# A change to a kernel

A Trainium2 kernel in Tile for eight cores. Each change is traced through the code before it is run; then its result is given, and at the end why.

## The inputs

From the reference program:

~~~python
kernel_name = 'mk_decoder_postln_d1_seqx_r8_69216d'
~~~

The reference program's inputs, by name, type and shape, before any split over the cores:

~~~text
x: bfloat16 [2, 256, 256]
ctx_2048: bfloat16 [2, 512, 256]
L0_attn_W_q: bfloat16 [256, 256]
L0_attn_W_kv: bfloat16 [256, 256]
L0_attn_W_o: bfloat16 [256, 256]
L0_xattn_wq: bfloat16 [256, 2048]
L0_xattn_wk: bfloat16 [256, 512]
L0_xattn_wv: bfloat16 [256, 512]
L0_xattn_wo: bfloat16 [2048, 256]
L0_xattn_wk_ctx: bfloat16 [256, 512]
L0_xattn_wv_ctx: bfloat16 [256, 512]
L0_xattn_q_norm_w: bfloat16 [128]
L0_xattn_k_norm_w: bfloat16 [128]
L0_ffn_w_gate: bfloat16 [1024, 256]
L0_ffn_w_up: bfloat16 [1024, 256]
L0_ffn_w_down: bfloat16 [256, 1024]
~~~

## The kernel

This version passes the check below.

~~~python
import numpy as np
import ml_dtypes
from concourse import mybir
import concourse.bass as bass
BF = mybir.dt.bfloat16
F32 = mybir.dt.float32
U16 = mybir.dt.uint16
I32 = mybir.dt.int32
AF = mybir.ActivationFunctionType
ALU = mybir.AluOpType
AX = mybir.AxisListType
GROUPS = [list(range(8))]
NEG = -1.0e30
SAFE = 60.0
def input_shard_spec():
    g = ("core_a", "core_b")
    r = ("core_a", "core_b", "hbm")
    return {
        "x": ("hbm", None, None),
        "ctx_2048": ("hbm", None, None),
        "L0_xattn_wq": (None, g),
        "L0_xattn_wk": (None, g),
        "L0_xattn_wv": (None, g),
        "L0_xattn_wk_ctx": (None, g),
        "L0_xattn_wv_ctx": (None, g),
        "L0_xattn_wo": (g, None),
        "L0_ffn_w_gate": (r, None),
        "L0_ffn_w_up": (r, None),
        "L0_ffn_w_down": (None, r),
    }
def _tables():
    n = np.arange(16)
    ang = 2 * np.pi * np.outer(np.arange(8), n) / 16
    cos, sin, alt = np.cos(ang), np.sin(ang), (-1.0) ** n
    ua = np.sqrt(2) / 4 * cos
    ua[0] = 0.25
    ub = -np.sqrt(2) / 4 * sin
    ub[0] = alt / 4
    g1 = cos / 16
    g2 = -cos / 16
    g2[0] = alt / 16
    g3 = -sin / 16
    ft = np.zeros((128, 192))
    gd = np.zeros((2, 128, 128))
    bo = np.zeros((128, 128))
    for h in range(8):
        c = slice(16 * h, 16 * h + 16)
        fa = slice(8 * h, 8 * h + 8)
        fb = slice(64 + 8 * h, 72 + 8 * h)
        ft[c, fa] = ua.T
        ft[c, fb] = ub.T
        ft[c, 128 + 8 * h:136 + 8 * h] = ua.T
        gd[0, fa, c], gd[0, fb, c] = g1, g2
        gd[1, fa, c], gd[1, fb, c] = g3, g3
        for u in (fa, fb):
            for w in (fa, fb):
                bo[u, w] = 1
    ident = np.eye(128)
    ones = np.ones((128, 128))
    tri = np.triu(ones)
    c1 = np.concatenate([ident, ft], 1)
    cen = np.eye(256) - 1.0 / 256
    cen = cen.reshape(2, 128, 256).transpose(1, 0, 2).reshape(128, 512)
    c1b = np.concatenate([tri, ones, bo, gd[0].T, gd[1].T], 1)
    inv = 1.0 / 10000.0 ** (np.arange(0, 128, 2) / 128)
    fr = np.outer(inv, np.arange(256))
    cs = np.concatenate([np.cos(fr)] * 2, 0)
    sn = np.concatenate([np.sin(fr), -np.sin(fr)], 0)
    i = np.arange(128)
    maskT = np.where(i[:, None] > i[None, :], NEG, 0.0)
    perm = np.roll(ident, 64, axis=0)
    blk = np.zeros((128, 128))
    for q in range(128):
        blk[(q % 4) * 32 + q // 4, q] = 1
    c2 = np.concatenate([cs, sn, maskT, maskT.T, 0.25 * ident, perm, blk], 1)
    bf = ml_dtypes.bfloat16
    return c1.astype(bf), c1b.astype(bf), cen.astype(bf), c2.astype(bf)
def _quant(nc, pool, x, o, nr, mfrac, maxn, tag, spread, eng=None, am=None):
    v = nc.vector
    eng = eng or v
    kk = 1.5 * 2.0 ** 7 * 2.0 ** -mfrac
    lim = maxn / 4
    P, w = x.shape
    mk = lambda s, nm: pool.tile(s, BF, name=f"{nm}{tag}")
    cb = lambda z: z.rearrange("p (r c b) -> p r c b", r=nr, b=4)
    bc = lambda z: z.rearrange("p (r b c) -> p r b c", r=nr, b=4)
    blocks = lambda z: cb(z).rearrange("p r c b -> p r b c") if spread else bc(z)
    if am is None:
        am = mk([P, nr, 4], "am")
        first = lambda lo=0, hi=nr: v.tensor_reduce(out=am[:, lo:hi], in_=blocks(x)[:, lo:hi], axis=AX.X, op=ALU.max, apply_absolute_value=True)
    else:
        first = None
    pw, iv, xn, ex, t = mk([P, nr, 4], "pw"), mk([P, nr, 4], "iv"), mk([P, w], "xn"), mk([P, w], "ex"), mk([P, w], "tq")
    def scaled(dst, src, z, dst_spread):
        if spread:
            return eng.tensor_tensor(out=cb(dst), in0=cb(src), in1=z[:].unsqueeze(2).broadcast_to([P, nr, 32, 4]), op=ALU.mult)
        d = cb(dst).rearrange("p r c b -> p r b c") if dst_spread else bc(dst)
        return eng.tensor_tensor(out=d, in0=bc(src), in1=z[:].unsqueeze(3).broadcast_to([P, nr, 4, 32]), op=ALU.mult)
    u = lambda z: z[:].bitcast(U16)
    return dict(
        am=first,
        pw=lambda: v.tensor_scalar(out=u(pw), in0=u(am), scalar1=0x7F80, scalar2=None, op0=ALU.bitwise_and),
        iv=lambda: v.tensor_scalar(out=u(iv), in0=u(pw), scalar1=-1.0, scalar2=float(0x7F00), op0=ALU.mult, op1=ALU.add),
        xn=lambda: scaled(xn[:], x, iv, False),
        cl=lambda: v.tensor_scalar(out=xn[:], in0=xn[:], scalar1=lim, scalar2=-lim, op0=ALU.min, op1=ALU.max),
        mk=lambda: v.tensor_scalar(out=u(ex), in0=u(xn), scalar1=0x7F80, scalar2=None, op0=ALU.bitwise_and),
        mx=lambda: v.tensor_scalar(out=ex[:], in0=ex[:], scalar1=0.25, scalar2=kk, op0=ALU.max, op1=ALU.mult),
        ad=lambda: v.tensor_tensor(out=t[:], in0=xn[:], in1=ex[:], op=ALU.add),
        sb=lambda: v.tensor_tensor(out=t[:], in0=t[:], in1=ex[:], op=ALU.subtract),
        ou=lambda: scaled(o, t[:], pw, True),
    )
def kernel(tc, ins, outs):
    nc = tc.nc
    out = outs[0]
    d1, d1b, dc, d2 = (nc.inline_tensor(t, name=f"tab{i}") for i, t in enumerate(_tables()))
    V, S, G, T = nc.vector, nc.scalar, nc.gpsimd, nc.tensor
    ET = mybir.EngineType
    ORDERED = {ET.PE, ET.Activation, ET.DVE}
    I = ins
    with tc.sbuf_pool(name="sb", bufs=1) as sb, tc.sbuf_pool(name="rot", bufs=3) as rot, \
            tc.psum_pool(name="pa", bufs=4) as pa, tc.psum_pool(name="pc", bufs=2) as pcl, tc.psum_pool(name="psc", bufs=2) as psc:
        def st(shape, dt, name):
            return sb.tile(shape, dt, name=name)
        def A(shape, dt, name):
            return pa.tile(shape, dt, name=name, tag="a")
        def C(shape, dt, name):
            return pcl.tile(shape, dt, name=name, tag="c")
        def Q(shape, dt, name):
            return psc.tile(shape, dt, name=name, tag="s")
        def load(eng, shape, src, name):
            t = st(shape, BF, name)
            eng.dma_start(out=t[:], in_=src)
            return t
        kp = lambda ap: ap.rearrange("(k p) d -> p k d", p=128)
        S.preload_act_table_set("natural_log_exp_and_others")
        x_nat = load(nc.sync, [128, 2, 256], kp(I["x"][0]), "x_nat")
        c1 = load(nc.scalar, [128, 320], d1[:, :], "c1")
        wq0 = load(nc.sync, [128, 2, 256], kp(I["L0_attn_W_q"][:, :]), "wq0")
        wkv0 = load(nc.scalar, [128, 2, 256], kp(I["L0_attn_W_kv"][:, :]), "wkv0")
        c1b = load(nc.sync, [128, 640], d1b[:, :], "c1b")
        wo0 = load(nc.gpsimd, [128, 2, 256], kp(I["L0_attn_W_o"][:, :]), "wo0")
        cen = load(nc.sync, [128, 512], dc[:, :], "cen")
        wffn = st([128, 768], BF, "wffn")
        nc.sync.dma_start(out=wffn[:, 0:256], in_=I["L0_ffn_w_gate"][:, :])
        nc.sync.dma_start(out=wffn[:, 256:512], in_=I["L0_ffn_w_up"][:, :])
        ctx = load(nc.gpsimd, [128, 4, 256], kp(I["ctx_2048"][0]), "ctx")
        nc.sync.dma_start(out=wffn[:, 512:768].rearrange("p (k c) -> p k c", k=2), in_=kp(I["L0_ffn_w_down"][:, :]))
        wkvc = st([128, 2, 256], BF, "wkvc")
        nc.sync.dma_start(out=wkvc[:, :, 0:128], in_=kp(I["L0_xattn_wk_ctx"][:, :]))
        nw = st([1, 2, 128], BF, "nw")
        nc.sync.dma_start(out=nw[:, 0, :], in_=I["L0_xattn_q_norm_w"][:].partition_broadcast(1))
        nc.sync.dma_start(out=nw[:, 1, :], in_=I["L0_xattn_k_norm_w"][:].partition_broadcast(1))
        wq = load(nc.gpsimd, [128, 2, 512], kp(I["L0_xattn_wq"][:, :]), "wq")
        c2 = load(nc.sync, [128, 1152], d2[:, :], "c2")
        nc.sync.dma_start(out=wkvc[:, :, 128:256], in_=kp(I["L0_xattn_wv_ctx"][:, :]))
        wkv = st([128, 2, 256], BF, "wkv")
        nc.sync.dma_start(out=wkv[:, :, 0:128], in_=kp(I["L0_xattn_wk"][:, :]))
        nc.sync.dma_start(out=wkv[:, :, 128:256], in_=kp(I["L0_xattn_wv"][:, :]))
        wo = load(nc.sync, [128, 4, 256], kp(I["L0_xattn_wo"][:, :]), "wo")
        ident = c1[:, 0:128]
        ft = c1[:, 128:320]
        tri = c1b[:, 0:128]
        ones = c1b[:, 128:256]
        bones = c1b[:, 256:384]
        gm = (c1b[:, 384:512], c1b[:, 512:640])
        cenv = cen[:].rearrange("p (k c) -> p k c", k=2)
        cosT = c2[:, 0:256]
        sinT = c2[:, 256:512]
        maskT = c2[:, 512:640]
        mask = c2[:, 640:768]
        qident = c2[:, 768:896]
        perm = c2[:, 896:1024]
        blk = c2[:, 1024:1152]
        eps5 = st([128, 1], F32, "eps5")
        V.memset(eps5[:], 1e-5)
        eps6 = st([128, 1], F32, "eps6")
        V.memset(eps6[:], 1e-6)
        va = st([128, 6, 129], BF, "va")
        V.memset(va[:, :, 128:129], 1.0)
        def rsqrt(dst, src, tag, bias=None, scale=1.0, mid=F32):
            l = rot.tile(list(dst.shape), mid, name=f"ln{tag}")
            if bias is None:
                S.activation(out=l[:], in_=src, func=AF.Ln, scale=scale)
            else:
                S.activation(out=l[:], in_=src, func=AF.Ln, bias=bias[0:dst.shape[0], :], scale=scale)
            return S.activation(out=dst, in_=l[:], func=AF.Exp, scale=-0.5)
        tok = lambda t: slice(t * 128, (t + 1) * 128)
        front = tc.manual_schedule(engines=ORDERED)
        front.__enter__()
        xT_p = A([128, 2, 256], BF, "xT_p")
        for k in range(2):
            for t in range(2):
                T.transpose(xT_p[:, k, tok(t)], x_nat[:, t, k * 128:(k + 1) * 128], ident)
        xT = st([128, 2, 256], BF, "xT")
        V.tensor_copy(out=xT[:], in_=xT_p[:])
        wpq = st([128, 2, 256], BF, "wpq")
        wq_p = A([128, 2, 256], F32, "wpq_p")
        for m in range(2):
            for k in range(2):
                T.matmul(wq_p[:, m, k * 128:(k + 1) * 128], lhsT=wq0[:, k, m * 128:(m + 1) * 128], rhs=ft[:, 0:128], start=True, stop=True)
        S.copy(out=wpq[:], in_=wq_p[:])
        wpk = st([128, 2, 384], BF, "wpk")
        for m in range(2):
            w_p = A([128, 384], F32, "wpk_p")
            for k in range(2):
                T.matmul(w_p[:, k * 192:(k + 1) * 192], lhsT=wkv0[:, k, m * 128:(m + 1) * 128], rhs=ft, start=True, stop=True)
            V.tensor_copy(out=wpk[:, m, :], in_=w_p[:])
        kvh = st([128, 2, 2, 192], BF, "kvh")
        ssk = st([128, 2, 2, 8], F32, "ssk")
        rsk1 = st([128, 2, 2, 8], F32, "rsk1")
        rsT = st([128, 2, 256], BF, "rsT")
        q1T = st([128, 2, 2, 128], BF, "q1T")
        prod = st([128, 2, 2, 2, 128], BF, "prod")
        q1_p, kv_p, ssT_p = [], [], []
        def s1_q(t):
            p = A([128, 2, 128], F32, "q1_p")
            q1_p.append(p)
            for o in range(2):
                for k in range(2):
                    T.matmul(p[:, o, :], lhsT=wpq[:, k, o * 128:(o + 1) * 128], rhs=xT[:, k, tok(t)], start=k == 0, stop=k == 1)
        def s1_kv(t):
            p = A([128, 2, 192], F32, "kv1_p")
            kv_p.append(p)
            for k in range(2):
                T.matmul(p[:], lhsT=xT[:, k, tok(t)], rhs=wpk[:, k, :], start=k == 0, stop=k == 1)
        def s1_sqT(t):
            sqT = rot.tile([128, 256], BF, name="sqT")
            S.activation(out=sqT[:], in_=q1_p[t][:].rearrange("p o t -> p (o t)"), func=AF.Square)
            ss = Q([128, 256], F32, "ssT_p")
            ssT_p.append(ss)
            T.matmul(ss[:], lhsT=bones, rhs=sqT[:], start=True, stop=True)
        def s1_sqk(t):
            sq = rot.tile([128, 2, 128], F32, name="sq")
            S.activation(out=sq[:], in_=kv_p[t][:, :, 0:128], func=AF.Square)
            s1_sqs[t] = sq
        s1_sqs = {}
        def s1_red(t):
            V.tensor_reduce(out=ssk[:, t], in_=s1_sqs[t][:].rearrange("p k (a h c) -> p k h a c", a=2, h=8), axis=AX.XY, op=ALU.add)
        def s1_rsk(t):
            rsqrt(rsk1[:, t], ssk[:, t], "s1")
        def s1_rsT(t):
            rsqrt(rsT[:, t], ssT_p[t][:], "qT")
        def s1_norm(t):
            for k in range(2):
                V.tensor_tensor(out=kvh[:, t, k].rearrange("p (a h c) -> p a h c", a=3, h=8),
                                in0=kv_p[t][:, k].rearrange("p (a h c) -> p a h c", a=3, h=8),
                                in1=rsk1[:, t, k].unsqueeze(1).unsqueeze(3).broadcast_to([128, 3, 8, 8]), op=ALU.mult)
        def s1_qn(t):
            V.tensor_tensor(out=q1T[:, t], in0=q1_p[t][:], in1=rsT[:, t].rearrange("p (o t) -> p o t", o=2), op=ALU.mult)
        def s1_scan(t):
            kc = Q([128, 2, 2, 128], F32, "kc_p")
            for j in range(2):
                for k in range(2):
                    c = slice(j * 64, j * 64 + 128)
                    if t == 0:
                        T.matmul(kc[:, j, k, :], lhsT=kvh[:, 0, k, c], rhs=tri, start=True, stop=True)
                    else:
                        T.matmul(kc[:, j, k, :], lhsT=kvh[:, 0, k, c], rhs=ones, start=True, stop=False)
                        T.matmul(kc[:, j, k, :], lhsT=kvh[:, 1, k, c], rhs=tri, start=False, stop=True)
            kcs[t] = kc
        kcs = {}
        def s1_prod(t):
            V.tensor_tensor(out=prod[:, t], in0=kcs[t][:], in1=q1T[:, t].unsqueeze(1).broadcast_to([128, 2, 2, 128]), op=ALU.mult)
        x1T = st([128, 2, 256], BF, "x1T")
        mm = st([128, 2, 2, 256], BF, "mm")
        xc_p = {}
        def s1_res(t):
            p = A([128, 2, 128], F32, "xc_p")
            xc_p[t] = p
            for o in range(2):
                for k in range(2):
                    T.matmul(p[:, o, :], lhsT=cenv[:, k, o * 128:(o + 1) * 128], rhs=xT[:, k, tok(t)], start=(o == 0 and k == 0), stop=False)
        def s1_out(t):
            p = xc_p[t]
            for o in range(2):
                for j in range(2):
                    for k in range(2):
                        T.matmul(p[:, o, :], lhsT=mm[:, j, k, o * 128:(o + 1) * 128], rhs=prod[:, t, j, k, :], start=False, stop=(o == 1 and j == 1 and k == 1))
        def s1_var1(t):
            p = xc_p[t]
            sq = rot.tile([128, 2, 128], BF, name="sqx")
            S.activation(out=sq[:], in_=p[:], func=AF.Square)
            rstd1[t] = sq
        def s1_var2(t):
            sq = rstd1[t]
            v = Q([128, 128], F32, "var_p")
            for o in range(2):
                T.matmul(v[:], lhsT=ones, rhs=sq[:, o, :], start=o == 0, stop=o == 1)
            rstd = rot.tile([128, 128], F32, name="rstd1")
            rsqrt(rstd[:], v[:], "x1", bias=eps5, scale=1.0 / 256)
            rstd1[t] = rstd
        rstd1 = {}
        def s1_apply(t):
            p, rstd = xc_p[t], rstd1[t]
            V.tensor_tensor(out=x1T[:, :, tok(t)], in0=p[:], in1=rstd[:].unsqueeze(1).broadcast_to([128, 2, 128]), op=ALU.mult)
        woT = st([128, 2, 256], BF, "woT")
        def mix1():
            woT_p = C([128, 2, 256], F32, "woT_p")
            for k in range(2):
                for o in range(2):
                    T.matmul(woT_p[:, k, :], lhsT=wo0[:, o, k * 128:(k + 1) * 128], rhs=cenv[:, o, :], start=o == 0, stop=o == 1)
            S.copy(out=woT[:], in_=woT_p[:])
        mps = []
        def mix2():
            for j in range(2):
                m_p = C([128, 2, 256], F32, "mm_p")
                mps.append(m_p)
                for k in range(2):
                    T.matmul(m_p[:, k, :], lhsT=gm[j], rhs=woT[:, k, :], start=True, stop=True)
        def mix3():
            for j in range(2):
                S.copy(out=mm[:, j], in_=mps[j][:])
        kT = st([128, 768], BF, "kT")
        rsk = st([128, 2], F32, "rsk")
        cT = st([128, 2, 512], BF, "cT")
        def ctx_T():
            for k in range(2):
                cp = C([128, 512], BF, "cT_p")
                for t in range(4):
                    T.transpose(cp[:, tok(t)], ctx[:, t, k * 128:(k + 1) * 128], ident)
                cps[k] = cp
        cps = {}
        def ctx_Tc(k):
            V.tensor_copy(out=cT[:, k, :], in_=cps[k][:])
        wcol = st([128, 3], F32, "wcol")
        tabs = st([128, 4, 256], BF, "tabs")
        def norm_tables():
            wc = C([128, 2], F32, "wc_p")
            for j in range(2):
                T.matmul(wc[:, j:j + 1], lhsT=nw[0:1, j, :], rhs=ident[0:1, 0:1], start=True, stop=True)
            V.tensor_copy(out=wcol[:, 0:2], in_=wc[:])
            V.tensor_scalar(out=wcol[:, 2:3], in0=wc[:, 0:1], scalar1=float(128.0 ** -0.5), scalar2=None, op0=ALU.mult)
        def rope_tables():
            for j, w in enumerate((2, 1)):
                G.tensor_scalar(out=tabs[:, 2 * j], in0=cosT, scalar1=wcol[:, w:w + 1], scalar2=1.0, op0=ALU.mult, op1=ALU.mult)
                G.tensor_scalar(out=tabs[:, 2 * j + 1], in0=sinT, scalar1=wcol[:, w:w + 1], scalar2=1.0, op0=ALU.mult, op1=ALU.mult)
        cx = {}
        def ctx_k1a():
            p = C([128, 512], F32, "ck_p")
            for k in range(2):
                T.matmul(p[:], lhsT=wkvc[:, k, 0:128], rhs=cT[:, k, :], start=k == 0, stop=k == 1)
            cx["p"] = p
        def ctx_k1b():
            p = cx["p"]
            sq = st([128, 512], BF, "sqc")
            S.activation(out=sq[:], in_=p[:], func=AF.Square)
            cx.update(p=p, sq=sq)
        def ctx_k2():
            sq = cx["sq"]
            ps = Q([128, 512], F32, "cs_p")
            T.matmul(ps[:], lhsT=ones, rhs=sq[:], start=True, stop=True)
            cx.update(ps=ps)
        def ctx_ln():
            cx["ln"] = st([128, 512], F32, "lnc")
            S.activation(out=cx["ln"][:], in_=cx["ps"][:], func=AF.Ln, bias=eps6[:], scale=1.0 / 128)
        def ctx_exp():
            cx["rs"] = st([128, 512], BF, "rsc")
            S.activation(out=cx["rs"][:], in_=cx["ln"][:], func=AF.Exp, scale=-0.5)
        def ctx_kT():
            V.scalar_tensor_tensor(out=kT[:, 0:512], in0=cx["p"][:], scalar=wcol[:, 1:2], in1=cx["rs"][:], op0=ALU.mult, op1=ALU.mult)
        def ctx_v():
            pv = C([128, 4, 128], F32, "cv_p")
            for t in range(4):
                for k in range(2):
                    T.matmul(pv[:, t, :], lhsT=cT[:, k, tok(t)], rhs=wkvc[:, k, 128:256], start=k == 0, stop=k == 1)
            cx["pv"] = pv
        def ctx_vc():
            V.tensor_copy(out=va[:, 0:4, 0:128], in_=cx["pv"][:])
        flag = st([1, 1], I32, "flag")
        def bound_flag():
            wm = st([1, 2], F32, "wm")
            V.tensor_reduce(out=wm[:], in_=nw[:], axis=AX.X, op=ALU.max, apply_absolute_value=True)
            bound = st([1, 1], F32, "bound")
            V.tensor_tensor(out=bound[:], in0=wm[:, 0:1], in1=wm[:, 1:2], op=ALU.mult)
            V.tensor_scalar(out=flag[:], in0=bound[:], scalar1=float(128.0 ** 0.5), scalar2=SAFE, op0=ALU.mult, op1=ALU.is_gt)
        qT = st([128, 2, 4, 128], BF, "qT")
        oT = st([128, 4, 256], BF, "oT")
        qp, kvp, sqs, rsq, tabq = {}, {}, {}, {}, {}
        bc4 = lambda z: z.unsqueeze(1).broadcast_to([128, 4, 128])
        def proj_q(t):
            p = A([128, 4, 128], F32, "q_p")
            qp[t] = p
            for h in range(4):
                for k in range(2):
                    T.matmul(p[:, h, :], lhsT=wq[:, k, h * 128:(h + 1) * 128], rhs=x1T[:, k, tok(t)], start=k == 0, stop=k == 1)
        def proj_kv(t):
            r = A([128, 4, 128], F32, "kv_p")
            kvp[t] = r
            for k in range(2):
                T.matmul(r[:, 0, :], lhsT=wkv[:, k, 0:128], rhs=x1T[:, k, tok(t)], start=k == 0, stop=k == 1)
            for k in range(2):
                T.matmul(r[:, 1, :], lhsT=x1T[:, k, tok(t)], rhs=wkv[:, k, 128:256], start=k == 0, stop=k == 1)
        def proj_sq(t):
            sq = rot.tile([128, 4, 128], BF, name="sqq")
            S.activation(out=sq[:], in_=qp[t][:], func=AF.Square)
            sk = rot.tile([128, 128], BF, name="sqk")
            S.activation(out=sk[:], in_=kvp[t][:, 0, :], func=AF.Square)
            sqs[t] = (sq, sk)
        def proj_ssq(t):
            ss = (Q if t == 0 else C)([128, 4, 128], F32, "ssq_p")
            T.matmul(ss[:], lhsT=ones, rhs=sqs[t][0][:], start=True, stop=True)
            rsq[t] = ss
        def proj_rs(t):
            rs = rot.tile([128, 512], BF, name="rsq")
            rsqrt(rs[:], rsq[t][:].rearrange("p h t -> p (h t)"), "q", bias=eps6, scale=1.0 / 128)
            rsq[t] = rs
        def proj_rope(t):
            ta = rot.tile([128, 4, 128], BF, name="ta")
            tb = rot.tile([128, 4, 128], BF, name="tb")
            V.tensor_tensor(out=ta[:], in0=qp[t][:], in1=bc4(tabs[:, 0, tok(t)]), op=ALU.mult)
            V.tensor_tensor(out=tb[:], in0=qp[t][:], in1=bc4(tabs[:, 1, tok(t)]), op=ALU.mult)
            tabq[t] = (ta, tb)
        def rope_pe(t):
            ta, tb = tabq[t]
            acc = C([128, 4, 128], F32, "acc_p")
            T.matmul(acc[:], lhsT=ident, rhs=ta[:], start=True, stop=False)
            T.matmul(acc[:], lhsT=perm, rhs=tb[:], start=False, stop=True)
            tabq[t] = acc
        def proj_k(t):
            r = kvp[t]
            ka = rot.tile([128, 128], BF, name="ka")
            kb = rot.tile([128, 128], BF, name="kb")
            V.tensor_tensor(out=ka[:], in0=r[:, 0, :], in1=tabs[:, 2, tok(t)], op=ALU.mult)
            V.tensor_tensor(out=kb[:], in0=r[:, 0, :], in1=tabs[:, 3, tok(t)], op=ALU.mult)
            kab[t] = (ka, kb)
        kab = {}
        def k_pe(t):
            r = kvp[t]
            ka, kb = kab[t]
            T.matmul(r[:, 2, :], lhsT=ident, rhs=ka[:], start=True, stop=False)
            T.matmul(r[:, 2, :], lhsT=perm, rhs=kb[:], start=False, stop=True)
            T.matmul(r[:, 3, 0:1], lhsT=sqs[t][1][:], rhs=ones[:, 0:1], start=True, stop=True)
        def proj_qT(t):
            V.tensor_tensor(out=qT[:, t], in0=tabq[t][:], in1=rsq[t][:].rearrange("p (h t) -> p h t", h=4), op=ALU.mult)
        def proj_kT(t):
            if t == 0:
                S.copy(out=kT[:, 512:640], in_=kvp[t][:, 2, :])
            else:
                V.tensor_copy(out=kT[:, 640:768], in_=kvp[t][:, 2, :])
        def proj_v(t):
            V.tensor_copy(out=va[:, 4 + t, 0:128], in_=kvp[t][:, 1, :])
        def proj_rsk(t):
            rsqrt(rsk[:, t:t + 1], kvp[t][:, 3, 0:1], "k", bias=eps6, scale=1.0 / 128)
        pT = [st([128, 5 + t, 4, 128], BF, f"pT{t}") for t in range(2)]
        ob = {}
        def score(t, c):
            sT = Q([128, 4, 128], F32, "sT")
            diag = c == 4 + t
            T.matmul(sT[:], lhsT=kT[:, c * 128:(c + 1) * 128], rhs=qT[:, t], start=True, stop=not diag)
            if diag:
                T.matmul(sT[:], lhsT=ident, rhs=maskT.unsqueeze(1).broadcast_to([128, 4, 128]), start=False, stop=True)
            S.activation(out=pT[t][:, c], in_=sT[:], func=AF.Exp, scale=rsk[:, c - 4:c - 3] if c >= 4 else 1.0)
        order = ((4, 0, 1, 2, 3), (0, 1, 2, 3, 4, 5))
        def av(t, c):
            first, last = c == order[t][0], c == order[t][-1]
            if first:
                ob[t] = [A([128, 2, 129], F32, "o_p") for _ in range(2)]
            for h in range(4):
                T.matmul(ob[t][h // 2][:, h % 2, :], lhsT=pT[t][:, c, h, :], rhs=va[:, c, :], start=(first and h % 2 == 0), stop=(last and h % 2 == 1))
        ons = {}
        def fin_norm(t):
            on = rot.tile([128, 4, 128], BF, name="on")
            ons[t] = on
            rl = rot.tile([128, 2, 2], F32, name="rl")
            for g in (1, 0):
                V.reciprocal(out=rl[:, g, :], in_=ob[t][g][:, :, 128])
            for g in range(2):
                if g and t:
                    for h in (2, 3):
                        S.activation(out=on[:, h, :], in_=ob[t][1][:, h - 2, 0:128], func=AF.Copy, scale=rl[:, 1, h - 2:h - 1])
                else:
                    V.tensor_tensor(out=on[:, 2 * g:2 * g + 2, :], in0=ob[t][g][:, :, 0:128], in1=rl[:, g, :].unsqueeze(2).broadcast_to([128, 2, 128]), op=ALU.mult)
        def fin_T(t):
            op = C([128, 4, 128], BF, "oT_p")
            for h in range(4):
                T.transpose(op[:, h, :], ons[t][:, h, :], ident)
            V.tensor_copy(out=oT[:, :, tok(t)], in_=op[:])
        send = st([128, 8, 2, 32], BF, "send")
        pp = {}
        def wo_res(t):
            pp[t] = C([128, 2, 128], F32, "wo_p")
            for o in range(2):
                T.matmul(pp[t][:, o, :], lhsT=qident, rhs=x1T[:, o, tok(t)], start=o == 0, stop=False)
        def wo_out(t):
            for o in range(2):
                for h in range(4):
                    T.matmul(pp[t][:, o, :], lhsT=wo[:, h, o * 128:(o + 1) * 128], rhs=oT[:, h, tok(t)], start=False, stop=(o == 1 and h == 3))
            for o in range(2):
                dst = send[:, :, o, 16 * t:16 * t + 16]
                src = pp[t][:, o, :].rearrange("p (j s) -> p s j", s=8)
                if o:
                    S.copy(out=dst, in_=src)
                else:
                    V.tensor_copy(out=dst, in_=src)
        wfq = st([128, 768], BF, "wfq")
        wsend = st([128, 768], BF, "wsend")
        wall = st([128, 8, 768], BF, "wall")
        def weights_T():
            wt = C([128, 768], BF, "wt_p")
            for j in range(6):
                T.transpose(wt[:, j * 128:(j + 1) * 128], wfq[:, j * 128:(j + 1) * 128], ident)
            wts.append(wt)
        wts = []
        def weights_up():
            wt = wts[0]
            V.tensor_copy(out=wsend[:, 0:512].rearrange("p (k c b) -> p k b c", k=4, b=4), in_=wt[:, 0:512].rearrange("p (k b c) -> p k b c", k=4, b=4))
        def weights_down():
            wt = wts[0]
            wd = st([128, 1], F32, "wd")
            V.tensor_reduce(out=wd[:], in_=wt[:, 512:768], axis=AX.X, op=ALU.add)
            V.tensor_scalar(out=wd[:], in0=wd[:], scalar1=-1.0 / 256, scalar2=None, op0=ALU.mult)
            V.tensor_scalar(out=wsend[:, 512:768], in0=wt[:, 512:768], scalar1=wd[:], scalar2=None, op0=ALU.add)
        def centre_wo():
            ws = st([128, 4], F32, "ws")
            V.tensor_reduce(out=ws[:], in_=wo[:], axis=AX.X, op=ALU.add)
            wm4 = st([128, 4], BF, "wm4")
            V.tensor_scalar(out=wm4[:], in0=ws[:], scalar1=1.0 / 256, scalar2=None, op0=ALU.mult)
            G.tensor_tensor(out=wo[:], in0=wo[:], in1=wm4[:].unsqueeze(2).broadcast_to([128, 4, 256]), op=ALU.subtract)
        wqs = _quant(nc, sb, wffn[:], wfq[:], 6, 1, 6.0, "w", False, eng=G)
        s1_q(0)
        s1_kv(0)
        s1_sqT(0)
        s1_sqk(0)
        s1_red(0)
        s1_rsk(0)
        mix1()
        wqs["am"](0, 4)
        s1_rsT(0)
        s1_q(1)
        s1_kv(1)
        s1_norm(0)
        mix2()
        wqs["am"](4, 6)
        wqs["pw"]()
        wqs["iv"]()
        wqs["xn"]()
        s1_qn(0)
        s1_scan(0)
        s1_res(0)
        s1_sqT(1)
        mix3()
        s1_sqk(1)
        s1_prod(0)
        ctx_T()
        ctx_Tc(0)
        ctx_Tc(1)
        s1_red(1)
        s1_out(0)
        s1_var1(0)
        s1_rsk(1)
        norm_tables()
        rope_tables()
        s1_var2(0)
        s1_norm(1)
        ctx_k1a()
        ctx_k1b()
        wqs["cl"]()
        wqs["mk"]()
        s1_scan(1)
        s1_apply(0)
        s1_rsT(1)
        wqs["mx"]()
        proj_q(0)
        proj_kv(0)
        s1_qn(1)
        ctx_k2()
        s1_prod(1)
        proj_sq(0)
        ctx_ln()
        proj_ssq(0)
        s1_res(1)
        s1_out(1)
        proj_rope(0)
        proj_rs(0)
        proj_k(0)
        rope_pe(0)
        k_pe(0)
        s1_var1(1)
        proj_qT(0)
        ctx_exp()
        proj_rsk(0)
        proj_kT(0)
        ctx_kT()
        s1_var2(1)
        score(0, 4)
        score(0, 0)
        s1_apply(1)
        proj_v(0)
        ctx_v()
        ctx_vc()
        proj_q(1)
        proj_kv(1)
        wqs["ad"]()
        wqs["sb"]()
        wqs["ou"]()
        proj_sq(1)
        score(0, 1)
        av(0, 4)
        proj_ssq(1)
        proj_rope(1)
        score(0, 2)
        av(0, 0)
        proj_rs(1)
        proj_k(1)
        rope_pe(1)
        k_pe(1)
        score(0, 3)
        av(0, 1)
        proj_qT(1)
        proj_kT(1)
        proj_v(1)
        weights_T()
        score(1, 0)
        av(0, 2)
        weights_up()
        weights_down()
        score(1, 1)
        av(0, 3)
        proj_rsk(1)
        centre_wo()
        fin_norm(0)
        score(1, 2)
        av(1, 0)
        fin_T(0)
        bound_flag()
        score(1, 3)
        av(1, 1)
        score(1, 4)
        av(1, 2)
        wo_res(0)
        wo_out(0)
        score(1, 5)
        wo_res(1)
        av(1, 3)
        av(1, 4)
        av(1, 5)
        fin_norm(1)
        fin_T(1)
        wo_out(1)
        front.__exit__(None, None, None)
        with tc.collective(replica_groups=GROUPS, shared_outs=[wall[:]], sems=1) as cc:
            (recv,) = cc.sems
            cc.remote_dma_broadcast_einops(wall[:], wsend[:], remote_sem=recv, repeat="R p f -> S p R f")
            cc.wait_inc(recv, 16, acquire=[wall[:]])
        _, (unsafe,) = nc.values_load_multi_w_load_instructions(
            flag[:], engines=[ET.PE, ET.Activation, ET.DVE, ET.Pool, ET.SP],
            min_val=0, max_val=1, skip_runtime_bounds_check_because="the flag is the result of a comparison")
        with tc.If(unsafe != 0):
            kn = st([128, 768], BF, "kn")
            V.tensor_copy(out=kn[:, 0:512], in_=kT[:, 0:512])
            for c in (4, 5):
                tp = C([128, 128], BF, "kn_p")
                T.transpose(tp[:], kT[:, c * 128:(c + 1) * 128], ident)
                kr = rot.tile([128, 128], BF, name="kr")
                V.tensor_scalar(out=kr[:], in0=tp[:], scalar1=rsk[:, c - 4:c - 3], scalar2=None, op0=ALU.mult)
                tp = C([128, 128], BF, "kn_p")
                T.transpose(tp[:], kr[:], ident)
                V.tensor_copy(out=kn[:, c * 128:(c + 1) * 128], in_=tp[:])
            for t in range(2):
                nk = 5 + t
                for h in range(4):
                    sc0 = Q([128, 512], F32, "sc0")
                    sc1 = Q([128, 256], F32, "sc1")
                    q = qT[:, t, h, :]
                    T.matmul(sc0[:], lhsT=q, rhs=kn[:, 0:512], start=True, stop=True)
                    n1 = (nk - 4) * 128
                    T.matmul(sc1[:, 0:n1], lhsT=q, rhs=kn[:, 512:nk * 128], start=True, stop=False)
                    T.matmul(sc1[:, n1 - 128:n1], lhsT=ident, rhs=mask, start=False, stop=True)
                    m2 = rot.tile([128, 2], F32, name="m2")
                    V.tensor_reduce(out=m2[:, 0:1], in_=sc0[:], axis=AX.X, op=ALU.max)
                    V.tensor_reduce(out=m2[:, 1:2], in_=sc1[:, 0:n1], axis=AX.X, op=ALU.max)
                    nm = rot.tile([128, 1], F32, name="nm")
                    V.tensor_reduce(out=nm[:], in_=m2[:], axis=AX.X, op=ALU.max, negate=True)
                    pr = rot.tile([128, 768], BF, name="pr")
                    l2 = rot.tile([128, 2], F32, name="l2")
                    S.activation(out=pr[:, 0:512], in_=sc0[:], func=AF.Exp, bias=nm[:], accum_out=l2[:, 0:1])
                    S.activation(out=pr[:, 512:512 + n1], in_=sc1[:, 0:n1], func=AF.Exp, bias=nm[:], accum_out=l2[:, 1:2])
                    ll = rot.tile([128, 1], F32, name="ll")
                    V.tensor_reduce(out=ll[:], in_=l2[:], axis=AX.X, op=ALU.add)
                    rl = rot.tile([128, 1], F32, name="rl2")
                    V.reciprocal(out=rl[:], in_=ll[:])
                    V.tensor_scalar(out=pr[:, 0:nk * 128], in0=pr[:, 0:nk * 128], scalar1=rl[:], scalar2=None, op0=ALU.mult)
                    ptp = C([128, 768], BF, "pT_p")
                    for c in range(nk):
                        T.transpose(ptp[:, c * 128:(c + 1) * 128], pr[:, c * 128:(c + 1) * 128], ident)
                    p2 = rot.tile([128, 768], BF, name="p2")
                    V.tensor_copy(out=p2[:, 0:nk * 128], in_=ptp[:, 0:nk * 128])
                    op = A([128, 128], F32, "o2_p")
                    for c in range(nk):
                        T.matmul(op[:], lhsT=va[:, c, 0:128], rhs=p2[:, c * 128:(c + 1) * 128], start=c == 0, stop=c == nk - 1)
                    S.copy(out=oT[:, h, tok(t)], in_=op[:])
            for t in range(2):
                wo_res(t)
                wo_out(t)
        got = st([128, 2, 8, 32], BF, "got")
        with tc.collective(replica_groups=GROUPS, shared_outs=[got[:]], sems=1) as cc:
            (recv,) = cc.sems
            cc.remote_dma_broadcast_einops(got[:], send[:], remote_sem=recv, rearrange="R p S o j -> S p o R j")
            cc.wait_inc(recv, 16, acquire=[got[:]])
        back = tc.manual_schedule(engines=ORDERED)
        back.__enter__()
        junk_p = Q([128, 512], F32, "junk_p")
        def warm(n):
            for _ in range(n):
                T.matmul(junk_p[:], lhsT=ident, rhs=c2[:, 0:512], start=True, stop=True)
        def inv_std(src, tag):
            junk = rot.tile([64, 256], BF, name=f"junk{tag}")
            ss = rot.tile([64, 1], F32, name=f"ss{tag}")
            S.activation(out=junk[:], in_=src, func=AF.Square, accum_out=ss[:])
            rstd = rot.tile([64, 1], F32, name=f"rstd{tag}")
            rsqrt(rstd[:], ss[:], f"l{tag}", bias=eps5, scale=1.0 / 256)
            return rstd
        warm(4)
        pxs = [A([64, 256], F32, "x2_p") for _ in range(2)]
        for px in pxs:
            for o in range(2):
                for r in range(4):
                    T.matmul(px[:, o * 128:(o + 1) * 128], lhsT=got[:, o, 2 * r:2 * r + 2, :].rearrange("p r j -> p (r j)"), rhs=blk, start=r == 0, stop=r == 3)
        warm(10)
        amr = st([64, 2, 4], F32, "amr")
        V.tensor_reduce(out=amr[:], in_=px[:].rearrange("p (r c b) -> p r b c", r=2, b=4), axis=AX.X, op=ALU.max, apply_absolute_value=True)
        rstd = inv_std(pxs[0][:], "2")
        x2 = st([64, 256], BF, "x2")
        xq = st([64, 256], BF, "xq")
        amx = st([64, 2, 4], BF, "amx")
        half = lambda z, k: z[:, k * 128:(k + 1) * 128]
        qx = [_quant(nc, sb, half(x2, k), half(xq, k), 1, 3, 7.5, f"x{k}", True, am=amx[:, k:k + 1, :]) for k in range(2)]
        V.tensor_scalar(out=amx[:], in0=amr[:], scalar1=rstd[:], scalar2=None, op0=ALU.mult)
        S.activation(out=half(x2, 1), in_=half(pxs[0], 1), func=AF.Copy, scale=rstd[:])
        S.preload_act_table_set("silu_and_others")
        V.tensor_scalar(out=half(x2, 0), in0=half(px, 0), scalar1=rstd[:], scalar2=None, op0=ALU.mult)
        for z in ("pw", "iv", "xn", "cl", "mk", "mx", "ad", "sb", "ou"):
            for k in range(2):
                qx[k][z]()
        xqT = st([128, 2, 64], BF, "xqT")
        xqp = C([128, 2, 64], BF, "xqT_p")
        py = C([64, 256], F32, "y_p")
        for k in range(2):
            T.transpose(xqp[:, k, :], half(xq, k), ident[0:64, 0:64])
        V.tensor_copy(out=xqT[:, 0, :], in_=xqp[:, 0, :])
        S.copy(out=xqT[:, 1, :], in_=xqp[:, 1, :])
        T.matmul(py[:], lhsT=ident[0:64, 0:64], rhs=x2[:].rearrange("p (r c b) -> p r b c", r=2, b=4), start=True, stop=False)
        hh = st([128, 2, 256], BF, "hh")
        hq = st([128, 2, 256], BF, "hq")
        sg = st([128, 2, 256], BF, "sg")
        pu = {}
        for c in range(2):
            pg = A([128, 256], F32, "g_p")
            pu[c] = A([128, 256], F32, "u_p")
            for j, p in enumerate((pg, pu[c])):
                for hf in range(2):
                    r0 = hf * 4 + 2 * c
                    for k in range(2):
                        T.matmul(p[hf * 64:(hf + 1) * 64, :].rearrange("p (r i) -> p r i", r=2), lhsT=xqT[:, k, :],
                                 rhs=wall[:, r0:r0 + 2, j * 256 + k * 128:j * 256 + (k + 1) * 128], start=k == 0, stop=k == 1)
            S.activation(out=sg[:, c], in_=pg[:], func=AF.Silu)
        S.preload_act_table_set("natural_log_exp_and_others")
        qh = [_quant(nc, sb, hh[:, c], hq[:, c], 2, 3, 7.5, f"h{c}", True) for c in range(2)]
        for c in range(2):
            qh[c]["hh"] = lambda c=c: V.tensor_tensor(out=hh[:, c], in0=pu[c][:], in1=sg[:, c], op=ALU.mult)
        for w in "0hh 0am 1hh 0pw 1am 0iv 1pw 0xn 1iv 0cl 1xn 0mk 1cl 0mx 1mk 0ad 1mx 0sb 1ad 0ou 1sb 1ou".split():
            qh[int(w[0])][w[1:]]()
        warm(12)
        hT = st([128, 2, 2, 128], BF, "hT")
        hp = [A([128, 2, 128], BF, "hT_p") for _ in range(2)]
        for c in range(2):
            for j in range(2):
                T.transpose(hp[c][:, j, :], hq[:, c, j * 128:(j + 1) * 128], ident)
        S.copy(out=hT[:, 0], in_=hp[0][:])
        V.tensor_copy(out=hT[:, 1], in_=hp[1][:])
        for c in range(2):
            for j in range(2):
                for hf in range(2):
                    T.matmul(py[:], lhsT=hT[:, c, j, hf * 64:(hf + 1) * 64], rhs=wall[:, hf * 4 + 2 * c + j, 512:768], start=False, stop=(c == 1 and j == 1 and hf == 1))
        rstd = inv_std(py[:], "3")
        x3 = st([64, 256], BF, "x3")
        V.tensor_scalar(out=x3[:], in0=py[:], scalar1=rstd[:], scalar2=None, op0=ALU.mult)
        back.__exit__(None, None, None)
        every = st([64, 8, 256], BF, "every")
        with tc.collective(replica_groups=GROUPS, shared_outs=[every[:]], sems=1) as cc:
            (recv,) = cc.sems
            cc.remote_dma_broadcast_einops(every[:], x3[:], remote_sem=recv, repeat="R p f -> S p R f")
            cc.wait_inc(recv, 16, acquire=[every[:]])
        nc.sync.dma_start(out=out[:, :, :].flatten().rearrange("(p r f) -> p r f", r=8, f=256), in_=every[:])
~~~

## The check

Each version is built for the chip and then run in the instruction-level simulator with its race detector on. The run must end, and the outputs must be finite and agree with the reference within bounds. A version can fail by a data race, a semaphore race, a deadlock, NaN or inf, wrong values, a read of memory that it has not written, or a refusal by the build. The simulator fills memory that was never written with NaN and refuses most reads of bytes that still belong to an earlier tile. Tile gives a tile its slot at its first write; tiles of one tag take their slots in the order in which the code first writes them, while other ready work may be reordered; a deadlock over slots is found when the kernel is built.

## Change 1, to the kernel above

~~~diff
--- before.py
+++ after.py
@@ -446,9 +446,9 @@
         def score(t, c):
             sT = Q([128, 4, 128], F32, "sT")
             diag = c == 4 + t
-            T.matmul(sT[:], lhsT=kT[:, c * 128:(c + 1) * 128], rhs=qT[:, t], start=True, stop=not diag)
             if diag:
-                T.matmul(sT[:], lhsT=ident, rhs=maskT.unsqueeze(1).broadcast_to([128, 4, 128]), start=False, stop=True)
+                T.matmul(sT[:], lhsT=ident, rhs=maskT.unsqueeze(1).broadcast_to([128, 4, 128]), start=True, stop=False)
+            T.matmul(sT[:], lhsT=kT[:, c * 128:(c + 1) * 128], rhs=qT[:, t], start=not diag, stop=True)
             S.activation(out=pT[t][:, c], in_=sT[:], func=AF.Exp, scale=rsk[:, c - 4:c - 3] if c >= 4 else 1.0)
         order = ((4, 0, 1, 2, 3), (0, 1, 2, 3, 4, 5))
         def av(t, c):
@@ -474,24 +474,31 @@
             op = C([128, 4, 128], BF, "oT_p")
             for h in range(4):
                 T.transpose(op[:, h, :], ons[t][:, h, :], ident)
-            V.tensor_copy(out=oT[:, :, tok(t)], in_=op[:])
+            if t:
+                S.copy(out=oT[:, 2:4, tok(t)], in_=op[:, 2:4])
+                V.tensor_copy(out=oT[:, 0:2, tok(t)], in_=op[:, 0:2])
+            else:
+                V.tensor_copy(out=oT[:, :, tok(t)], in_=op[:])
         send = st([128, 8, 2, 32], BF, "send")
         pp = {}
         def wo_res(t):
-            pp[t] = C([128, 2, 128], F32, "wo_p")
+            pp[t] = [C([128, 128], F32, "wo_p"), A([128, 128], F32, "wo_p")]
             for o in range(2):
-                T.matmul(pp[t][:, o, :], lhsT=qident, rhs=x1T[:, o, tok(t)], start=o == 0, stop=False)
+                T.matmul(pp[t][o][:], lhsT=qident, rhs=x1T[:, o, tok(t)], start=True, stop=False)
         def wo_out(t):
             for o in range(2):
                 for h in range(4):
-                    T.matmul(pp[t][:, o, :], lhsT=wo[:, h, o * 128:(o + 1) * 128], rhs=oT[:, h, tok(t)], start=False, stop=(o == 1 and h == 3))
+                    T.matmul(pp[t][o][:], lhsT=wo[:, h, o * 128:(o + 1) * 128], rhs=oT[:, h, tok(t)], start=False, stop=h == 3)
             for o in range(2):
                 dst = send[:, :, o, 16 * t:16 * t + 16]
-                src = pp[t][:, o, :].rearrange("p (j s) -> p s j", s=8)
+                src = pp[t][o][:].rearrange("p (j s) -> p s j", s=8)
                 if o:
                     S.copy(out=dst, in_=src)
                 else:
                     V.tensor_copy(out=dst, in_=src)
+        def warm(n, junk):
+            for _ in range(n):
+                T.matmul(junk[:], lhsT=ident, rhs=c2[:, 0:512], start=True, stop=True)
         wfq = st([128, 768], BF, "wfq")
         wsend = st([128, 768], BF, "wsend")
         wall = st([128, 8, 768], BF, "wall")
@@ -511,11 +518,14 @@
             V.tensor_scalar(out=wd[:], in0=wd[:], scalar1=-1.0 / 256, scalar2=None, op0=ALU.mult)
             V.tensor_scalar(out=wsend[:, 512:768], in0=wt[:, 512:768], scalar1=wd[:], scalar2=None, op0=ALU.add)
         def centre_wo():
-            ws = st([128, 4], F32, "ws")
-            V.tensor_reduce(out=ws[:], in_=wo[:], axis=AX.X, op=ALU.add)
-            wm4 = st([128, 4], BF, "wm4")
-            V.tensor_scalar(out=wm4[:], in0=ws[:], scalar1=1.0 / 256, scalar2=None, op0=ALU.mult)
-            G.tensor_tensor(out=wo[:], in0=wo[:], in1=wm4[:].unsqueeze(2).broadcast_to([128, 4, 256]), op=ALU.subtract)
+            w, src = 128, wo
+            while w:
+                dst = st([128, 4, w], F32, f"ws{w}")
+                G.tensor_tensor(out=dst[:], in0=src[:, :, 0:w], in1=src[:, :, w:2 * w], op=ALU.add)
+                w, src = w // 2, dst
+            wm4 = st([128, 4, 1], BF, "wm4")
+            G.tensor_scalar(out=wm4[:], in0=src[:], scalar1=1.0 / 256, scalar2=1.0, op0=ALU.mult, op1=ALU.mult)
+            G.tensor_tensor(out=wo[:], in0=wo[:], in1=wm4[:].broadcast_to([128, 4, 256]), op=ALU.subtract)
         wqs = _quant(nc, sb, wffn[:], wfq[:], 6, 1, 6.0, "w", False, eng=G)
         s1_q(0)
         s1_kv(0)
@@ -550,15 +560,16 @@
         s1_rsk(1)
         norm_tables()
         rope_tables()
+        centre_wo()
         s1_var2(0)
         s1_norm(1)
         ctx_k1a()
         ctx_k1b()
+        s1_apply(0)
         wqs["cl"]()
+        s1_scan(1)
+        s1_rsT(1)
         wqs["mk"]()
-        s1_scan(1)
-        s1_apply(0)
-        s1_rsT(1)
         wqs["mx"]()
         proj_q(0)
         proj_kv(0)
@@ -577,65 +588,67 @@
         k_pe(0)
         s1_var1(1)
         proj_qT(0)
+        proj_kT(0)
+        proj_rsk(0)
         ctx_exp()
-        proj_rsk(0)
-        proj_kT(0)
         ctx_kT()
+        score(0, 4)
         s1_var2(1)
-        score(0, 4)
         score(0, 0)
         s1_apply(1)
         proj_v(0)
         ctx_v()
         ctx_vc()
+        score(0, 1)
         proj_q(1)
         proj_kv(1)
+        av(0, 4)
         wqs["ad"]()
         wqs["sb"]()
         wqs["ou"]()
         proj_sq(1)
-        score(0, 1)
-        av(0, 4)
+        score(0, 2)
+        av(0, 0)
         proj_ssq(1)
         proj_rope(1)
-        score(0, 2)
-        av(0, 0)
         proj_rs(1)
+        score(0, 3)
+        av(0, 1)
         proj_k(1)
         rope_pe(1)
         k_pe(1)
-        score(0, 3)
-        av(0, 1)
         proj_qT(1)
         proj_kT(1)
         proj_v(1)
+        av(0, 2)
+        score(1, 0)
         weights_T()
-        score(1, 0)
-        av(0, 2)
+        av(0, 3)
         weights_up()
         weights_down()
         score(1, 1)
-        av(0, 3)
+        fin_norm(0)
         proj_rsk(1)
-        centre_wo()
-        fin_norm(0)
+        bound_flag()
+        av(1, 0)
         score(1, 2)
-        av(1, 0)
+        av(1, 1)
         fin_T(0)
-        bound_flag()
         score(1, 3)
-        av(1, 1)
+        av(1, 2)
         score(1, 4)
-        av(1, 2)
         wo_res(0)
         wo_out(0)
+        av(1, 3)
         score(1, 5)
         wo_res(1)
-        av(1, 3)
         av(1, 4)
         av(1, 5)
         fin_norm(1)
+        junk = Q([128, 512], F32, "junk_p")
+        warm(3, junk)
         fin_T(1)
+        warm(2, junk)
         wo_out(1)
         front.__exit__(None, None, None)
         with tc.collective(replica_groups=GROUPS, shared_outs=[wall[:]], sems=1) as cc:
@@ -700,9 +713,6 @@
         back = tc.manual_schedule(engines=ORDERED)
         back.__enter__()
         junk_p = Q([128, 512], F32, "junk_p")
-        def warm(n):
-            for _ in range(n):
-                T.matmul(junk_p[:], lhsT=ident, rhs=c2[:, 0:512], start=True, stop=True)
         def inv_std(src, tag):
             junk = rot.tile([64, 256], BF, name=f"junk{tag}")
             ss = rot.tile([64, 1], F32, name=f"ss{tag}")
@@ -710,13 +720,13 @@
             rstd = rot.tile([64, 1], F32, name=f"rstd{tag}")
             rsqrt(rstd[:], ss[:], f"l{tag}", bias=eps5, scale=1.0 / 256)
             return rstd
-        warm(4)
+        warm(4, junk_p)
         pxs = [A([64, 256], F32, "x2_p") for _ in range(2)]
         for px in pxs:
             for o in range(2):
                 for r in range(4):
                     T.matmul(px[:, o * 128:(o + 1) * 128], lhsT=got[:, o, 2 * r:2 * r + 2, :].rearrange("p r j -> p (r j)"), rhs=blk, start=r == 0, stop=r == 3)
-        warm(10)
+        warm(10, junk_p)
         amr = st([64, 2, 4], F32, "amr")
         V.tensor_reduce(out=amr[:], in_=px[:].rearrange("p (r c b) -> p r b c", r=2, b=4), axis=AX.X, op=ALU.max, apply_absolute_value=True)
         rstd = inv_std(pxs[0][:], "2")
@@ -760,7 +770,7 @@
             qh[c]["hh"] = lambda c=c: V.tensor_tensor(out=hh[:, c], in0=pu[c][:], in1=sg[:, c], op=ALU.mult)
         for w in "0hh 0am 1hh 0pw 1am 0iv 1pw 0xn 1iv 0cl 1xn 0mk 1cl 0mx 1mk 0ad 1mx 0sb 1ad 0ou 1sb 1ou".split():
             qh[int(w[0])][w[1:]]()
-        warm(12)
+        warm(12, junk_p)
         hT = st([128, 2, 2, 128], BF, "hT")
         hp = [A([128, 2, 128], BF, "hT_p") for _ in range(2)]
         for c in range(2):
~~~

### Trace

1. The hunks in diff order.
 - `score`: on the diagonal the mask matmul now opens the group and the kT·qT matmul closes it (tag "s").
 - `fin_T`: for t=1 the copy out of `op` is split between ScalarE and VectorE (tag "c").
 - `wo_res`/`wo_out`: one [128,2,128] tile of tag "c" becomes two [128,128] tiles, one of tag "c" and one of tag "a".
 - `warm` moves up and takes a tile.
 - `centre_wo`: a VectorE reduction becomes a GpSimd halving tree with tiles `ws128`…`ws1`.
 - Order list: `centre_wo`, `s1_apply(0)`, `s1_scan(1)`, `s1_rsT(1)`, `proj_kT(0)`, `proj_rsk(0)`, scores, avs, `fin_norm(0)` and `bound_flag` move.
 - A front `junk` tile of tag "s" with `warm(3)` and `warm(2)`.
 - Later `warm` calls pass `junk_p`.

2. `score`. For (0,4), diag is true: the mask matmul has `start=True, stop=False`, then `start=not diag` gives False and `stop=True`. For (0,0) the single matmul has start True and stop True; (1,5) is diagonal as (0,4) is. Does the second matmul add to all 512 columns? The mask matmul writes the full [128,4,128], so every has_written bit is set and, as the Trainium skill's PSUM page states, a flagless matmul then adds. Masked entries become -1e30 plus a small score, which `Exp` with a positive scale takes to 0; unmasked ones are 0 plus the score. The result is the same sum.

3. `fin_T(1)`. `S.copy(out=oT[:, 2:4, tok(t)], in_=op[:, 2:4])` and the VectorE half read one bank, 1 KiB of bf16. Could the two engines collide? They access the same tile, and Tile serializes two engines on one bank of one tensor. Halves 0:2 and 2:4 cover all four heads, and the writes to `oT` are disjoint. Closed by that tracking.

4. `wo_res`/`wo_out` values. For each o: `start=True, stop=False` on its own tile, then h=0..3 with `start=False, stop=h==3`. Each tile is its own bank, so one group's start cannot clear the other's bits. `src` is [128,128] rearranged to [128,8,16], and `dst` is `send[:, :, o, 16t:16t+16]`, also [128,8,16]. Shapes agree.

5. Tag "a", 4 slots. First writes in order: xT_p, wpq_p, wpk_p, wpk_p, q1_0, kv1_0, q1_1, kv1_1, xc_0, q_p0, kv_p0, xc_1, q_p1, kv_p1, o_0a, o_0b, o_1a, o_1b, wo_0, wo_1. Can any allocation precede the release it needs?
 - o_0a and o_0b at `av(0, 4)` need kv_p0 and xc_1 gone: `proj_rsk(0)`, `proj_kT(0)`, `proj_v(0)` and `s1_apply(1)` all stand earlier.
 - o_1a and o_1b at `av(1, 0)` need two free slots: `proj_rope(1)`, `proj_k(1)`, `k_pe(1)`, `proj_kT(1)`, `proj_v(1)` and `proj_rsk(1)`, after which q_p1 and kv_p1 are released, stand earlier, and so does `fin_norm(0)`.
 - wo_0 needs one slot beside those of o_1a and o_1b: `fin_norm(0)`, which releases both t=0 accumulators, precedes `wo_res(0)`.
 - wo_1 needs one such slot too: both t=0 accumulators and wo_0 are released by then.
 - The later x2_p tiles need two free slots: `fin_norm(1)`, which releases o_1a and o_1b, stands earlier.
 Every release stands ahead in the written order, so no wait points forward.

6. Tag "c", 2 slots, late part: ck_p, acc_0, cv_p, ssq_1, acc_1, wt_p, oT_0, wo_0, wo_1, oT_1. `ctx_v` follows `proj_qT(0)` and `ctx_kT`, so both slots are free. `proj_ssq(1)` and `rope_pe(1)` follow `ctx_vc` and `proj_rs(1)`. `weights_T` follows `proj_qT(1)`. `fin_T(0)` follows `weights_down()`, the last reader of wt_p. wo_0 is released in `wo_out(0)`; wo_1 stays live from `wo_res(1)` to `wo_out(1)`, and oT_1 takes the other slot. No cycle.

7. Tag "s", 2 slots: ssT_0, kc_0, ssT_1, var_0, kc_1, cs_p, ssq_0, sT(0,4), var_1, sT(0,0), …, sT(1,5), junk. kc_1 at `s1_scan(1)` comes before `s1_rsT(1)` releases ssT_1. Is a slot free? var_0 is read by the `Ln` inside `s1_var2(0)`, earlier in both versions, so its slot is available. cs_p follows `s1_rsT(1)`; ssq_0 follows `s1_prod(1)` and `ctx_ln`. Each sT is read by its own activation. junk comes after score(1,5); its last access is `warm(2, junk)`, so sc0 and sc1 in the `If` have both slots. junk is only written, by TensorE in order, and nothing reads it.

8. Producers before the moved consumers. `score(0, 4)` needs qT (`proj_qT(0)`), kT 512:640 (`proj_kT(0)` after `k_pe(0)`) and rsk column 0: all earlier. `score(0, 1)` needs `ctx_kT`: earlier. `av(0, 4)` needs va[:,4] from `proj_v(0)`; `av(0, 0)` needs `ctx_vc`. Av against score: av(0,1) after score(0,1), av(0,3) after score(0,3), av(1,0) after score(1,0), av(1,1) after score(1,1), av(1,2) after score(1,2), av(1,3) after score(1,3), av(1,4) after score(1,4), av(1,5) after score(1,5). `order` starts t=0 with chunk 4 and ends with 3, matching the call sequence, so `first` and `last` fall rightly. `fin_norm(0)` comes after `av(0, 3)`. `s1_apply(0)` follows `s1_var2(0)`; `s1_scan(1)` follows `s1_norm(1)`; `s1_qn(1)` follows `s1_rsT(1)`.

9. `centre_wo`. w=128: `ws128` [128,4,128] = wo[:,:,0:128] + wo[:,:,128:256]. w=64: columns 0:64 plus 64:128 of ws128. Last, w=1: `ws1` [128,4,1]; then w=0 ends the loop and src is ws1. Every source column has been written. The sums are fp32, 4·255·4 = 4080 bytes per partition in all, a small growth. `wm4` is sum/256 in bf16, as earlier, broadcast from [128,4,1]. All operands are in SBUF, legal for GpSimd. Could a later Pool add read stale bytes? Each partition reads only what its own core wrote, and Tile tracks the dependency besides. The wo load is a tracked DMA; `wo_out` and the `If` branch read wo after the in-place subtract.

10. Could the earlier `centre_wo` block TensorE for ever? It waits only for the wo DMA, and follows `rope_tables` in the text; `wqs["ou"]` waits on VectorE's `sb`, which has no dependence on wo. Whichever order Pool takes, progress holds.

11. Names. `warm` reads `ident` and `c2`, both defined and loaded. Every remaining call passes two arguments: 3, 2, 4, 10, 12. The local `junk` in `inv_std` is separate. `bound_flag` reads only `nw`, and its tiles are unchanged.

12. Weighing. No fault survived. The riskiest new access is the tag "a" tile that `wo_res(0)` takes while o_1a and o_1b are open; `fin_norm(0)`, written before `av(1, 0)`, closes it by releasing both t=0 accumulators. The forecast is that the version builds, runs to the end and agrees with the reference.

Verdict before the run: it passes the check (chance of passing: 90 in 100).

### Result

The version passed the check.

## Why change 1 passed

A near version deadlocked:

~~~text
concourse.bass_interp.DeadlockException: Deadlock detected!
Tile oT_p_631 (needed by I-632, InstMatmult from kernel.py::476) is waiting for a slot of tag 'c' of pool 'pc' (bufs=2); all of that tag's slots are held by wo_p_608, wo_p_609.
If the tiles on a line above must be live at the same time, raise bufs= for their tag or give some of them another tag.
Core 0, ins I-633, InstMatmult from kernel.py::476 deadlocked waiting for instruction I-632, InstMatmult from kernel.py::476 to start in instruction I-633
Core 0, ins I-634, InstMatmult from kernel.py::476 deadlocked waiting for instruction I-632, InstMatmult from kernel.py::476 to start in instruction I-634
[cut]
~~~

From that version to this one:

~~~diff
--- before.py
+++ after.py
@@ -483,5 +483,5 @@
         pp = {}
         def wo_res(t):
-            pp[t] = [C([128, 128], F32, "wo_p") for _ in range(2)]
+            pp[t] = [C([128, 128], F32, "wo_p"), A([128, 128], F32, "wo_p")]
             for o in range(2):
                 T.matmul(pp[t][o][:], lhsT=qident, rhs=x1T[:, o, tok(t)], start=True, stop=False)
~~~

The place where the near version broke is tag "c", which has `bufs=2`, at `fin_T(1)`. The written order is `wo_res(1)`, `av(1, 4)`, `av(1, 5)`, `fin_norm(1)`, `fin_T(1)`, `wo_out(1)`. `wo_res(1)` opens its output tiles, and only the copies in `wo_out(1)` release them. Between the two, `fin_T(1)` needs a "c" slot for `oT_p`, and the matmuls of `wo_out(1)` read the `oT` that `fin_T(1)` fills.

The near version took both tiles from "c". The message shows that: `oT_p_631` waits, and "all of that tag's slots are held by wo_p_608, wo_p_609". The message does not give t. The code does: `fin_T(0)` is written before `wo_res(0)`, so the waiting tile belongs to `fin_T(1)` and the holders to `wo_res(1)`. The circle is closed by data as well as by queue order, since `wo_out(1)` cannot run before `fin_T(1)`.

The line that keeps the version right is `pp[t] = [C([128, 128], F32, "wo_p"), A([128, 128], F32, "wo_p")]`. One "c" slot stays free for `oT_p`. The "a" tag, with four slots, has room: `fin_norm(0)` has released both `o_p` tiles of t=0, and only those of t=1 remain open. In the earlier kernel one [128, 2, 128] "c" tile per t did the same.

The rule comes from the code's `bufs=` and the message.

The trace in hindsight. The forecast was right. Step 6 decided it: it keeps one "c" tile live "from `wo_res(1)` to `wo_out(1)`" and gives `oT_p` the other slot, which is exactly the place where the near version stopped. Step 5 covers the cost on the other side, the two extra tiles of tag "a". Step 12 named the tag "a" tile as the riskiest access, while the near run points to tag "c"; both were traced. The pass settles the slot order of tags "c", "a" and "s" at the build, and the values of the mask-first sum and of the halving tree in the simulator. A chip run is not run.

To carry over. When one PSUM tile is split into two that stay open across another allocation of the same tag, count the live tiles of that tag at that allocation against `bufs`, and check that the release does not itself need the waiting tile.
